# A change to a kernel

A Trainium2 kernel in raw Bass. Each change is traced through the code before it is run; then its result is given, and at the end why.

## The inputs

From the reference program:

~~~python
kernel_name = 'mk_decoder_preln_d1_seqx_r8_652bb2'
~~~

The reference program's inputs, by name, type and shape:

~~~text
x: float32 [16, 128, 128]
ctx_1024: float32 [16, 128, 128]
L0_attn_W_in: float32 [812, 128]
L0_attn_dt_bias: float32 [4]
L0_attn_B_norm_w: float32 [128]
L0_attn_C_norm_w: float32 [128]
L0_attn_B_bias: float32 [4, 128]
L0_attn_C_bias: float32 [4, 128]
L0_attn_D_param: float32 [4]
L0_attn_out_norm_w: float32 [256]
L0_attn_W_out: float32 [128, 256]
L0_xattn_W_Q: float32 [16, 128, 8]
L0_xattn_W_K: float32 [16, 128, 8]
L0_xattn_W_V: float32 [16, 128, 8]
L0_xattn_g_w: float32 [128, 128]
L0_xattn_g_b: float32 [128]
L0_xattn_out_w: float32 [128, 128]
L0_xattn_out_b: float32 [128]
L0_ffn_w1: float32 [512, 128]
L0_ffn_conv_w: float32 [512, 1, 3]
L0_ffn_conv_b: float32 [512]
L0_ffn_w2: float32 [128, 512]
~~~

## The kernel

This version passes the check below. Parts that the changes do not touch are left out, as marked.

~~~python
from contextlib import ExitStack
import numpy as np
import concourse.bass as bass
from concourse import mybir
F32 = mybir.dt.float32
BF16 = mybir.dt.bfloat16
ALU = mybir.AluOpType
ACT = mybir.ActivationFunctionType
AX = mybir.AxisListType
B, S, D = 16, 128, 128
QUAD = 4
NQ = B // QUAD
H = 4
HD = 64
DI = H * HD
ROT = 32
XH = 16
XE = D // XH
DH = 512
HC = DH // 128
SM = 3 * H + ROT + 2 * H
EPS = 1e-5
A_FLOOR = 1e-4
MAGIC = 1.5 * 2.0 ** 23
PI = float(np.nextafter(np.float32(np.pi), np.float32(0)))
NF = 2 * ROT + 1
def bass_decoder_block(nc, a, out):
    with ExitStack() as ctx:
        def sb(name, shape, dt=F32):
            return ctx.enter_context(nc.sbuf_tensor(name, shape, dt))
        def sem(name):
            return ctx.enter_context(nc.semaphore(name))
        bank = [ctx.enter_context(nc.psum_tensor(f"bank{i}", [128, 512], F32)) for i in range(8)]
        x = sb("x", [128, B, D])
        zv = sb("zv", [128, B, 2 * DI])
        bcs = sb("bcs", [128, B, 2 * D + SM])
# ... lines 37 to 164 left out
        names = """
# ... lines 166 to 168 left out
            dots_ready eps_ready eps_set ex_ready extra_psum extra_ready extra_w f_psum featT_psum
            featT_ready gate_ready gb_ready gram_psum grs_ready gstd_ready gth_ready gv_ready
            gvar_ready hT_psum h_psum h_scale h_small hc1_ready hc2_ready hc_ready hdq_ready
            hqT_psum hqT_ready hro_ready hsl_ready hsum_ready hth_ready kbd_ready kcm_ready kq_ready
# ... lines 173 to 184 left out
        def quads(eng, body):
            body(0, True)
            with eng.Fori(1, NQ) as g:
                body(g, False)
        def skewed(eng, start, body):
            start()
            body(0, True, False)
            with eng.Fori(1, NQ - 1) as g:
                body(g, False, False)
            body(NQ - 1, False, True)
        def held(eng, semaphore, value, first):
            if not first:
                eng.wait_ge(semaphore, value)
        def due(eng, semaphore, value):
            if not isinstance(value, int) or value > 0:
                eng.wait_ge(semaphore, value)
        def begun(n):
            return not isinstance(n, int) or n >= 0
        def bank0_order(first, last):
            order = []
            for i in range(QUAD + 2):
                if i < QUAD and not last:
                    order.append(("norm", i))
                if i >= 2 and not first:
                    order.append(("sum", i - 2))
                if 1 <= i <= QUAD and not first:
                    order.append(("gated", i - 1))
            return order
        def bank0_reads(kind, i, g, first, last):
            before = QUAD if first else 2 * QUAD + 3 * QUAD * (g - 1)
            return before + bank0_order(first, last).index((kind, i)) + 1
        BANK0_TAIL = 2 * QUAD + 3 * QUAD * (NQ - 2) + 2 * QUAD
        def pair_swapped(bank_, lo, step):
            return bass.AP(bank_, lo + 1, [[512, 128], [step, 2], [2, 64], [-1, 2]])
        CB, CC, CD, CA, CT, C1, C2, CG = 0, D, 2 * D, 2 * D + H, 2 * D + 2 * H, 2 * D + 3 * H, 2 * D + 4 * H, 2 * D + 5 * H
        WB = 2 * D + SM
# ... lines 221 to 239 left out
            def load_context(g, first):
                if first:
                    sp_.wait_ge(s["mb_ready"], 1)
                for b in range(QUAD):
                    held(sp_, s["kv_psum"], QUAD * g + b - 3, first)
                    sp_.dma_start(ctxq[:, b, :], a["ctxT"][:, bass.ds(QUAD * g + b, 1), :]).then_inc(s_ctx[b], 16)
            quads(sp_, load_context)
            out_r = out.rearrange("b s d -> s b d")
            def store(g, first):
                sp_.wait_ge(s["xo_ready"], QUAD * g + QUAD)
                sp_.dma_start(out_r[:, bass.ds(QUAD * g, QUAD), :], xo[:, :, :]).then_inc(s["stored"], 16)
# ... lines 251 to 254 left out
        def _(gp):
            gp.memset(ones[:, :], 1.0).then_inc(s["memset_done"], 1)
            gp.memset(feat[:, :, 2 * ROT:NF], 1.0).then_inc(s["memset_done"], 1)
            def keep_normed(g, first):
                for b in range(QUAD):
                    n = QUAD * g + b
                    gp.wait_ge(s["xnT_ready"], n + 1)
                    gp.tensor_copy(xnT_all[:, n, :], xnT[:, b, :]).then_inc(s["xnT_kept"], 1)
            quads(gp, keep_normed)
            def fetch_normed(g, first):
                for b in range(QUAD):
                    n = QUAD * g + b
                    if b == 0 and first:
                        gp.wait_ge(s["bcs_psum"], B)
                        gp.wait_ge(s["xnT_kept"], B)
                    held(gp, s["big_psum"], n - 3, first)
                    gp.tensor_copy(xnT[:, b, :], xnT_all[:, n, :]).then_inc(s["xnT_fetched"], 1)
# ... lines 272 to 303 left out
            def xpos_sum(n, b, first):
                gp.wait_ge(s["qk_t"], 2 * n + 2)
                held(gp, s["qkt_ready"], n - 3, first)
                held(gp, s["kcm_ready"], 3 * (n - 3), first)
                gp.tensor_tensor(qk[:, b], qk1[:, b], qk2[:, b], ALU.add).then_inc(s["qk_ready"], 1)
            def gate_bias(n, b, first):
                gp.wait_ge(s["gv_ready"], n + 1)
                held(gp, s["gate_ready"], n - 3, first)
                gp.tensor_tensor(gb[:, b, :], gv[:, b, 0, :], g_b[:, :], ALU.add).then_inc(s["gb_ready"], 1)
            head_of = hm[:, :].unsqueeze(1).unsqueeze(3).broadcast_to([128, 4, 4, 32])
            def spread_queries(n, b, first):
                gp.wait_ge(s["qkt_ready"], n + 1)
                held(gp, s["out_psum"], n - 1, first and b < 2)
                gp.tensor_tensor(qexp[:, b % 2], qkt[:, b % 2, 0, :].rearrange("p (g u) -> p g u", g=4).unsqueeze(2)
                                 .broadcast_to([128, 4, 4, 32]), head_of, ALU.mult).then_inc(s["qexp_ready"], 1)
            def squares(n, b, first):
                gp.wait_ge(s["cen_ready"], n + 1)
                held(gp, s["gvar_ready"], n - 3, first)
                gp.tensor_tensor(csq[:, b, :], cen[:, n, :], cen[:, n, :], ALU.mult).then_inc(s["csq_ready"], 1)
            def retention_start():
                gp.wait_ge(s["gram_psum"], B)
                gp.memset(kbd[:, :, :, :, :], 0.0).then_inc(s["blocks_zero"], 1)
                gp.memset(mbd[:, :, :, :, :], 0.0).then_inc(s["blocks_zero"], 1)
                gp.wait_ge(s["o_psum"], B)
                gp.memset(kcm[:, :, :, :, :], 0.0).then_inc(s["blocks_zero"], 1)
                gp.memset(vbd[:, :, :, :, :], 0.0).then_inc(s["blocks_zero"], 1)
                gp.wait_ge(s["w2_loaded"], W2)
                for b in range(QUAD):
                    xpos_sum(b, b, True)
                    gate_bias(b, b, True)
            def gated(n, g, b, chunk_products):
                gp.wait_ge(s["xn2_ready"], n + 1)
                gp.wait_ge(s["ln_stats"], B + n + 1)
                gp.tensor_tensor(x[:, n, :], x[:, n, :], o_b[:, :], ALU.add).then_inc(s["xb_ready"], 1)
                gp.wait_ge(s["grs_ready"], g + 1)
                gp.wait_ge(s["csq_ready"], n + 1)
                c3 = cen[:, n, :].rearrange("p (h e) -> p h e", h=XH)
                gp.tensor_tensor(c3, c3, grs[:, n, :].unsqueeze(2).broadcast_to([128, XH, XE]), ALU.mult)\
                    .then_inc(s["rn_ready"], 1)
                gp.wait_ge(s["rn_ready"], n + 1)
                gp.wait_ge(s["gate_ready"], n + 1)
                gp.wait_ge(s["out_psum"], chunk_products)
                gp.tensor_tensor(rg[:, b, :], cen[:, n, :], gate[:, n, :], ALU.mult).then_inc(s["rg_ready"], 1)
            def retention(g, first, last):
                for i in range(QUAD + 3):
                    n = QUAD * g + i
                    if i < QUAD:
                        spread_queries(n, i, first)
                    if 1 <= i <= QUAD and not first:
                        gated(n - 1 - QUAD, g - 1, i - 1, n - 1)
                    if i >= 3:
                        squares(n - 3, i - 3, first)
                    if i >= 3 and not last:
                        xpos_sum(n + QUAD - 3, i - 3, False)
                        gate_bias(n + QUAD - 3, i - 3, False)
            skewed(gp, retention_start, retention)
            for b in range(QUAD):
                gated(B - QUAD + b, NQ - 1, b, B)
        @block.scalar
        def _(act):
            act.wait_ge(s["ln_mv"], 1)
            act.wait_ge(s["eps_ready"], 1)
            act.activation(std[:, 0, :], mv[:, 0, :, 1], ACT.Sqrt, bias=eps[:, 0:1]).then_inc(s["ln_std"], 1)
            act.wait_ge(s["extra_psum"], 1)
            act.activation(w_bcs[:, C1:CG], bank[6][:, 0:2 * H], ACT.Copy).then_inc(s["extra_ready"], 1)
            act.wait_ge(s["const_psum"], 1)
            act.activation(hbc[:, :], bank[7][:, 0:H], ACT.Copy).then_inc(s["const_ready"], 1)
            def xnT_copy(n, b, first):
                act.wait_ge(s["xnT_psum"], n + 1)
                held(act, s["bcs_psum"], n - 3, first)
                held(act, s["xnT_kept"], n - 3, first)
                act.activation(xnT[:, b, :], bank[b % 2][:, 0:S], ACT.Copy).then_inc(s["xnT_ready"], 1)
            def bc_squares(n, b, first):
                act.wait_ge(s["bcs_ready"], n + 1)
                held(act, s["bc_sq"], 2 * n - 6, first)
                act.activation(junk[:, b, 0, :], bcs[:, n, CB:CB + D], ACT.Square,
                               accum_out=ssq[:, n, 0:1]).then_inc(s["bc_sq"], 1)
                act.activation(junk[:, b, 1, :], bcs[:, n, CC:CC + D], ACT.Square,
                               accum_out=ssq[:, n, 1:2]).then_inc(s["bc_sq"], 1)
            def project_start():
                for b in range(QUAD):
                    xnT_copy(b, b, True)
            def project(g, first, last):
                for b in range(QUAD):
                    n = QUAD * g + b
                    if not last:
                        xnT_copy(n + QUAD, b, False)
                    bc_squares(n, b, first)
            skewed(act, project_start, project)
            act.wait_ge(s["bc_sq"], 2 * B)
            act.activation(bcstd[:, :, :], ssq[:, :, :], ACT.Sqrt, bias=eps[:, 0:1], scale=1.0 / D).then_inc(s["bc_std"], 1)
# ... lines 395 to 399 left out
            def gate_and_values(g, first):
                for b in range(QUAD):
                    n = QUAD * g + b
                    act.wait_ge(s["big_psum"], n + 1)
                    act.activation(zv[:, n, :], bank[4 + b % 2][:, :], ACT.Copy).then_inc(s["zv_ready"], 1)
# ... lines 405 to 418 left out
            def turned(g, first):
                for b in range(QUAD):
                    n = QUAD * g + b
                    act.wait_ge(s["rotT_psum"], n + 1)
                    act.activation(rotT[:, :, n, :], bank[b % 2][:, 0:2 * S].rearrange("p (k s) -> p k s", k=2),
                                   ACT.Copy).then_inc(s["rotT_ready"], 1)
            quads(act, turned)
            def turned_values(n, b):
                act.wait_ge(s["ygT_psum"], n + 1)
                due(act, s["o_psum"], n - 1)
                act.activation(ygT[:, b % 2].rearrange("p i s -> p (i s)"), bank[0][:, 0:2 * S], ACT.Copy)\
                    .then_inc(s["ygT_ready"], 1)
            def out_kept(n):
                act.wait_ge(s["o_psum"], n + 1)
                act.activation(osum[:, n, :], bank[1][:, 0:D], ACT.Copy).then_inc(s["o_kept"], 1)
            def y_norm(g):
                act.wait_ge(s["y_sq"], QUAD * g + QUAD)
                act.activation(ystd[:, bass.ds(QUAD * g, QUAD)], ssy[:, bass.ds(QUAD * g, QUAD)], ACT.Sqrt,
                               bias=eps[:, 0:1], scale=1.0 / DI).then_inc(s["y_std"], 1)
# ... lines 438 to 471 left out
            def xn2T_copy(n, b, first):
                act.wait_ge(s["xn2T_psum"], n + 1)
                held(act, s["qg_psum"], n - 3, first)
                act.activation(xnT[:, b, :], bank[0][:, 0:S], ACT.Copy).then_inc(s["bank0_read"], 1)
            def gate_values(n, b, first):
                act.wait_ge(s["qk_t"], 2 * n + 2)
                held(act, s["state_psum"], n - 3, first)
                held(act, s["vbd_ready"], 4 * (n - 3), first)
                held(act, s["gb_ready"], n - 3, first)
                act.activation(gv[:, b], bass.AP(bank[2 + b % 2], D, [[512, 128], [2 * D, 2], [1, D]]),
                               ACT.Copy).then_inc(s["gv_ready"], 1)
            def retention_start():
                for i in range(QUAD + 1):
                    if i < QUAD:
                        xn2T_copy(i, i, True)
                    if i >= 1:
                        gate_values(i - 1, i - 1, True)
            def block_operands(n, b, first):
                act.wait_ge(s["qk_ready"], n + 1)
                if first and b == 0:
                    act.wait_ge(s["blocks_zero"], 4)
                held(act, s["state_psum"], n - 1, first and b < 2)
                k_tok, v_tok = (t.rearrange("p (g u) -> p g u", g=4) for t in (qk[:, b, 1, :], gv[:, b, 1, :]))
                for c in range(1, 4):
                    act.activation(kcm[0:32 * c, b % 2, :, c, :], k_tok[0:32 * c], ACT.Copy).then_inc(s["kcm_ready"], 1)
                act.wait_ge(s["qkt_ready"], n + 1)
                held(act, s["sim_psum"], n - 1, first and b < 2)
                k_chan = qkt[:, b % 2, 1, :].rearrange("p (g u) -> p g u", g=4)
                for c in range(4):
                    r = slice(32 * c, 32 * c + 32)
                    act.activation(kbd[r, b % 2, :, c, :], k_chan[r], ACT.Copy).then_inc(s["kbd_ready"], 1)
                held(act, s["out_psum"], n - 1, first and b < 2)
                for c in range(4):
                    r = slice(32 * c, 32 * c + 32)
                    act.activation(vbd[r, b % 2, :, c, :], v_tok[r], ACT.Copy).then_inc(s["vbd_ready"], 1)
            def gate_tanh(n, b, first):
                act.wait_ge(s["gb_ready"], n + 1)
                held(act, s["gate_ready"], n - 3, first)
                act.activation(gth[:, b, :], gb[:, b, :], ACT.Tanh, scale=0.5).then_inc(s["gth_ready"], 1)
            def states(n, b):
                act.wait_ge(s["state_psum"], n + 1)
                for c in range(4):
                    act.activation(mbd[32 * c:32 * c + 32, b % 2, :, c, :],
                                   bass.AP(bank[5], 32 * c * 512, [[512, 32], [128 + 32, 4], [1, 32]]),
                                   ACT.Copy).then_inc(s["mbd_ready"], 1)
            def group_deviation(g):
                act.wait_ge(s["gvar_ready"], QUAD * g + QUAD)
                act.activation(gstd[:, bass.ds(QUAD * g, QUAD), :], gvar[:, bass.ds(QUAD * g, QUAD), :], ACT.Sqrt,
                               bias=eps[:, 0:1], scale=1.0 / XE).then_inc(s["gstd_ready"], 1)
            def gated_turned(n, b, chunk_products):
                act.wait_ge(s["rgT_psum"], n + 1)
                act.wait_ge(s["out_psum"], chunk_products)
                act.activation(rgT[:, b, :], bank[0][:, S:2 * S], ACT.Copy).then_inc(s["bank0_read"], 1)
            def sum_kept(n, b):
                act.wait_ge(s["xo_psum"], n + 1)
                act.wait_ge(s["ln_stats"], B + QUAD + n - QUAD + 1)
                act.activation(xo[:, b, :], bank[0][:, 2 * S:2 * S + D], ACT.Copy).then_inc(s["bank0_read"], 1)
            def retention(g, first, last):
                for i in range(QUAD + 2):
                    n = QUAD * g + i
                    if 1 <= i <= QUAD:
                        states(n - 1, i - 1)
                    if i < QUAD and not last:
                        xn2T_copy(n + QUAD, i, False)
                    if i < QUAD:
                        block_operands(n, i, first)
                        gate_tanh(n, i, first)
                    if i == 0 and not first:
                        group_deviation(g - 1)
                    if i >= 2 and not last:
                        gate_values(n + QUAD - 2, i - 2, False)
                    if i >= 2 and not first:
                        sum_kept(n - 2 - QUAD, i - 2)
                    if 1 <= i <= QUAD and not first:
                        gated_turned(n - 1 - QUAD, i - 1, n)
            skewed(act, retention_start, retention)
            group_deviation(NQ - 1)
            for b in range(QUAD + 1):
                if b < QUAD:
                    gated_turned(B - QUAD + b, b, B)
                if b >= 1:
                    sum_kept(B - QUAD + b - 1, b - 1)
            act.wait_ge(s["ln_mv"], 3)
            act.activation(std[:, 2, :], mv[:, 2, :, 1], ACT.Sqrt, bias=eps[:, 0:1]).then_inc(s["ln_std"], 1)
            def rounded_in(g, first):
                for b in range(QUAD):
                    act.wait_ge(s["qs_ready"], g + 1)
                    held(act, s["xd_ready"], QUAD * g + b - 3, first)
                    act.activation(xr[:, b, :], x3[:, b, :], ACT.Identity, scale=qs[:, b:b + 1],
                                   bias=eps[:, 2:3]).then_inc(s["xr_ready"], 1)
            def xdT_copy(g):
                act.wait_ge(s["xdT_psum"], g + 1)
                act.activation(xdT[:, bass.ds(QUAD * g, QUAD), :].rearrange("p b s -> p (b s)"), bank[0][:, :],
                               ACT.Copy).then_inc(s["xdT_ready"], 1)
            def quantise(g, first, last):
                if not last:
                    rounded_in(g + 1, False)
                xdT_copy(g)
            skewed(act, lambda: rounded_in(0, True), quantise)
            def conv_middle(g, c, first):
                m = HC * g + c
                act.wait_ge(s["h_psum"], m + 1)
                held(act, s["hsl_ready"], m - 3, first)
                act.activation(hcv[:, c].rearrange("p b s -> p (b s)"), bank[2 + c % 2][:, :], ACT.Identity,
                               scale=cw[:, c, 1:2], bias=cw[:, c, 3:4]).then_inc(s["hc_ready"], 1)
            def silu_tanh(g, c, first):
                m = HC * g + c
                act.wait_ge(s["hc2_ready"], m + 1)
                held(act, s["hsl_ready"], m - 3, first)
                act.activation(hth[:, c], hcv[:, c], ACT.Tanh, scale=0.5).then_inc(s["hth_ready"], 1)
            def rounded_hidden(n, b, first):
                act.wait_ge(s["h_scale"], n + 1)
                held(act, s["hqT_psum"], n - 1, first and b < 2)
                act.activation(hro[:, b % 2, :], bank[4 + b][:, :], ACT.Identity, scale=hr2[:, b:b + 1],
                               bias=eps[:, 2:3]).then_inc(s["hro_ready"], 1)
            def hidden_turned(n, b, first):
                act.wait_ge(s["hqT_psum"], n + 1)
                held(act, s["f_psum"], n - 1, first and b < 2)
                act.activation(hqT[:, b % 2].rearrange("p c s -> p (c s)"), bank[0][:, :], ACT.Identity,
                               bias=eps[:, 3:4]).then_inc(s["hqT_ready"], 1)
            def ffn_start():
                for i in range(HC + 1):
                    if i < HC:
                        conv_middle(0, i, True)
                    if i >= 1:
                        silu_tanh(0, i - 1, True)
            def ffn(g, first, last):
                for i in range(QUAD + 1):
                    if i < HC and not last:
                        conv_middle(g + 1, i, False)
                    if i < QUAD:
                        rounded_hidden(QUAD * g + i, i, first)
                    if i >= 1:
                        if not last:
                            silu_tanh(g + 1, i - 1, False)
                        hidden_turned(QUAD * g + i - 1, i - 1, first)
            skewed(act, ffn_start, ffn)
        @block.vector
        def _(ve):
            count = [0]
            def link(ins):
                count[0] += 1
                ins.then_inc(s["small"], 1)
                ve.wait_ge(s["small"], count[0])
            def linked(ins, semaphore, value):
                ins.then_inc(semaphore, 1)
                ve.wait_ge(semaphore, value)
            def stats(layer, n):
                ve.bn_stats(st[:, n, :], x[:, n, :]).then_inc(s["ln_stats"], 1)
            def mean_var(layer):
                ve.wait_ge(s["ln_stats"], B * (layer + 1))
                link(ve.tensor_tensor(ma[:, 0], st[:, :, 1], st[:, :, 4], ALU.add))
                link(ve.tensor_tensor(ma[:, 1], st[:, :, 1], st[:, :, 4], ALU.subtract))
                link(ve.tensor_tensor(ma[:, 2], st[:, :, 2], st[:, :, 5], ALU.add))
                link(ve.tensor_scalar(mv[:, layer, :, 0], ma[:, 0], 0.5, None, ALU.mult))
                link(ve.scalar_tensor_tensor(out=ma[:, 3], in0=ma[:, 1], scalar=D / 4.0, in1=ma[:, 1], op0=ALU.mult,
                                             op1=ALU.mult))
                link(ve.tensor_tensor(ma[:, 0], ma[:, 2], ma[:, 3], ALU.add))
                ve.tensor_scalar(mv[:, layer, :, 1], ma[:, 0], 1.0 / D, None, ALU.mult).then_inc(s["ln_mv"], 1)
            def recip_std(layer):
                ve.wait_ge(s["ln_std"], layer + 1)
                link(ve.reciprocal(rstd[:, layer, :], std[:, layer, :]))
            def normed(dst, layer, n):
                return ve.tensor_scalar(dst, x[:, n, :], mv[:, layer, n, 0:1], rstd[:, layer, bass.ds(n, 1)],
                                        ALU.subtract, ALU.mult)
# ... lines 637 to 650 left out
            def xn1(n, b, first):
                held(ve, s["xnT_psum"], n - 3, first)
                normed(xn[:, b, :], 0, n).then_inc(s["xn_ready"], 1)
            def project_start():
                for b in range(QUAD):
                    xn1(b, b, True)
            def project(g, first, last):
                for b in range(QUAD):
                    n = QUAD * g + b
                    if not last:
                        xn1(n + QUAD, b, False)
                    ve.wait_ge(s["bcs_psum"], n + 1)
                    ve.tensor_copy(bcs[:, n, :], bank[2 + b % 2][:, 0:WB]).then_inc(s["bcs_ready"], 1)
            skewed(ve, project_start, project)
            ve.wait_ge(s["w1_loaded"], W1)
            ve.wait_ge(s["bcs_ready"], B)
# ... lines 667 to 758 left out
            def y_factor(g):
                ve.wait_ge(s["y_std"], g + 1)
                linked(ve.reciprocal(yr[:, bass.ds(QUAD * g, QUAD)], ystd[:, bass.ds(QUAD * g, QUAD)]), s["yr_ready"], g + 1)
            def first_sum(n):
                ve.wait_ge(s["o_kept"], n + 1)
                linked(ve.scalar_tensor_tensor(out=x[:, n, :], in0=osum[:, n, :], scalar=yr[:, bass.ds(n, 1)], in1=x[:, n, :],
                                               op0=ALU.mult, op1=ALU.add), s["x1_ready"], n + 1)
                stats(1, n)
# ... lines 767 to 824 left out
            def xn2(n, b, first):
                held(ve, s["xn2T_psum"], n - 3, first)
                normed(xn[:, b, :], 1, n).then_inc(s["xn2_ready"], 1)
            def xpos(n, b, first):
                ve.wait_ge(s["kv_psum"], n + 1)
                held(ve, s["qk_ready"], n - 3, first)
                q_k = bass.AP(bank[2 + b % 2], 0, [[512, 128], [2 * D, 2], [1, D]])
                ve.tensor_tensor(qk1[:, b], q_k, xc[...], ALU.mult).then_inc(s["qk_t"], 1)
                ve.tensor_tensor(qk2[:, b].rearrange("p k (e r) -> p k e r", r=2), pair_swapped(bank[2 + b % 2], 0, 2 * D),
                                 xs[...].rearrange("p k (e r) -> p k e r", r=2), ALU.mult).then_inc(s["qk_t"], 1)
            def retention_start():
                for b in range(QUAD):
                    xn2(b, b, True)
                for b in range(QUAD):
                    xpos(b, b, True)
            head_of = hm[:, :].unsqueeze(1).unsqueeze(3).broadcast_to([128, 4, 4, 32])
            def to_channels(n, b, first):
                ve.wait_ge(s["qk_ready"], n + 1)
                held(ve, s["qexp_ready"], n - 1, first and b < 2)
                held(ve, s["kbd_ready"], 4 * (n - 1), first and b < 2)
                ve.transpose(qkt[:, b % 2].rearrange("p k d -> p (k d)"), qk[:, b].rearrange("p k d -> p (k d)"))\
                    .then_inc(s["qkt_ready"], 1)
            def scores(n, b, first):
                ve.wait_ge(s["sim_psum"], n + 1)
                held(ve, s["out_psum"], n - 1, first and b < 2)
                ve.tensor_tensor(sim[:, b % 2].rearrange("p g c u -> p (g c) u"),
                                 bank[(1, 4)[b % 2]][:, :].rearrange("p (g u) -> p g u", u=32),
                                 cmask[:, :].unsqueeze(1).broadcast_to([128, 16, 32]), ALU.mult).then_inc(s["sim_ready"], 1)
            def collect(n, b, first):
                ve.wait_ge(s["out_psum"], n + 1)
                linked(ve.tensor_tensor(ex[:, b % 2], bank[6 + b % 2][:, :].rearrange("p (g c u) -> p g c u", g=4, c=4),
                                        head_of, ALU.mult), s["ex_ready"], n + 1)
                linked(ve.tensor_reduce(hsum[:, b % 2], ex[:, b % 2].rearrange("p g c u -> p g u c"), AX.X, ALU.add),
                       s["hsum_ready"], n + 1)
                held(ve, s["cen_ready"], n - 3, first)
                linked(ve.transpose(ret[:, b, :], hsum[:, b % 2].rearrange("p g u -> p (g u)")), s["ret_ready"], n + 1)
                r3 = ret[:, b, :].rearrange("p (h e) -> p h e", h=XH)
                linked(ve.tensor_reduce(rsum[:, b, :], r3, AX.X, ALU.add), s["rsum_ready"], n + 1)
                ve.scalar_tensor_tensor(out=cen[:, n, :].rearrange("p (h e) -> p h e", h=XH),
                                        in0=rsum[:, b, :].unsqueeze(2).broadcast_to([128, XH, XE]), scalar=-1.0 / XE,
                                        in1=r3, op0=ALU.mult, op1=ALU.add).then_inc(s["cen_ready"], 1)
            def doubled_gate(n, b):
                ve.wait_ge(s["gth_ready"], n + 1)
                ve.scalar_tensor_tensor(out=gate[:, n, :], in0=gth[:, b, :], scalar=1.0, in1=gb[:, b, :],
                                        op0=ALU.add, op1=ALU.mult).then_inc(s["gate_ready"], 1)
            def variance(n, b):
                ve.wait_ge(s["csq_ready"], n + 1)
                ve.tensor_reduce(gvar[:, n, :], csq[:, b, :].rearrange("p (h e) -> p h e", h=XH), AX.X, ALU.add)\
                    .then_inc(s["gvar_ready"], 1)
            def group_factor(g):
                ve.wait_ge(s["gstd_ready"], g + 1)
                ve.reciprocal(grs[:, bass.ds(QUAD * g, QUAD), :], gstd[:, bass.ds(QUAD * g, QUAD), :])\
                    .then_inc(s["grs_ready"], 1)
            def second_sum(n, b, reads):
                ve.wait_ge(s["bank0_read"], reads)
                ve.wait_ge(s["xb_ready"], n + 1)
                linked(ve.tensor_tensor(x[:, n, :], xo[:, b, :], x[:, n, :], ALU.add), s["x2_ready"], n + 1)
                stats(2, n)
            def retention(g, first, last):
                for i in range(QUAD + 3):
                    n = QUAD * g + i
                    if i == 1 and not first:
                        group_factor(g - 1)
                    if i < QUAD:
                        to_channels(n, i, first)
                    if 1 <= i <= QUAD:
                        scores(n - 1, i - 1, first)
                    if i < QUAD and not last:
                        xn2(n + QUAD, i, False)
                    if 2 <= i < QUAD + 2 and not last:
                        xpos(n + QUAD - 2, i - 2, False)
                    if 1 <= i <= QUAD:
                        doubled_gate(n - 1, i - 1)
                    if 2 <= i < QUAD + 2:
                        collect(n - 2, i - 2, first)
                    if i >= 3:
                        variance(n - 3, i - 3)
                        if not first:
                            second_sum(n - 3 - QUAD, i - 3, bank0_reads("sum", i - 3, g, first, last))
            skewed(ve, retention_start, retention)
            group_factor(NQ - 1)
            for b in range(QUAD):
                second_sum(B - QUAD + b, b, BANK0_TAIL + 2 * b + (3 if b < QUAD - 1 else 2))
            mean_var(2)
            recip_std(2)
            def magnitudes(g, first):
                for b in range(QUAD):
                    n = QUAD * g + b
                    held(ve, s["xr_ready"], n - 3, first)
                    normed(x3[:, b, :], 2, n).then_inc(s["x3_ready"], 1)
                ve.wait_ge(s["x3_ready"], QUAD * g + QUAD)
                linked(ve.tensor_reduce(am[...], x3[...], AX.X, ALU.max, apply_absolute_value=True), s["q_small"], 2 * g + 1)
                held(ve, s["xd_ready"], QUAD * g, first)
                linked(ve.tensor_scalar(dq[...], am[...], 1e-5, 1.0 / 127.0, ALU.max, ALU.mult), s["q_small"], 2 * g + 2)
                ve.reciprocal(qs[...], dq[...]).then_inc(s["qs_ready"], 1)
            def stepped(g, first):
                for b in range(QUAD):
                    n = QUAD * g + b
                    ve.wait_ge(s["xr_ready"], n + 1)
                    held(ve, s["xdT_psum"], g, first)
                    ve.tensor_scalar(xd[:, b, :], xr[:, b, :], MAGIC, dq[:, b:b + 1], ALU.subtract, ALU.mult)\
                        .then_inc(s["xd_ready"], 1)
            def quantise(g, first):
                magnitudes(g, first)
                stepped(g, first)
            quads(ve, quantise)
            def conv_sides(g, c):
                m = HC * g + c
                ve.wait_ge(s["hc_ready"], m + 1)
                hp = bank[2 + c % 2][:, :].rearrange("p (b s) -> p b s", b=QUAD)
                linked(ve.scalar_tensor_tensor(out=hcv[:, c, :, 1:S], in0=hp[:, :, 0:S - 1], scalar=cw[:, c, 0:1],
                                               in1=hcv[:, c, :, 1:S], op0=ALU.mult, op1=ALU.add), s["hc1_ready"], m + 1)
                ve.scalar_tensor_tensor(out=hcv[:, c, :, 0:S - 1], in0=hp[:, :, 1:S], scalar=cw[:, c, 2:3],
                                        in1=hcv[:, c, :, 0:S - 1], op0=ALU.mult, op1=ALU.add).then_inc(s["hc2_ready"], 1)
            def doubled_silu(g, c, first):
                m = HC * g + c
                ve.wait_ge(s["hth_ready"], m + 1)
                held(ve, s["hT_psum"], QUAD * g, first)
                ve.scalar_tensor_tensor(out=hsl[:, c], in0=hth[:, c], scalar=1.0, in1=hcv[:, c],
                                        op0=ALU.add, op1=ALU.mult).then_inc(s["hsl_ready"], 1)
            def hidden_scale(n, b, first):
                ve.wait_ge(s["hT_psum"], n + 1)
                linked(ve.tensor_reduce(hm1[:, b:b + 1], bank[4 + b][:, :], AX.X, ALU.max, apply_absolute_value=True),
                       s["h_small"], 2 * n + 1)
                linked(ve.tensor_scalar(hm2[:, b:b + 1], hm1[:, b:b + 1], 2e-5, 1.0 / 127.0, ALU.max, ALU.mult),
                       s["h_small"], 2 * n + 2)
                held(ve, s["hro_ready"], n - 3, first)
                ve.reciprocal(hr2[:, b:b + 1], hm2[:, b:b + 1]).then_inc(s["h_scale"], 1)
                held(ve, s["xo_ready"], n - 3, first)
                ve.tensor_scalar(hdq[:, b:b + 1], hm2[:, b:b + 1], wsc[:, 0:1], None, ALU.mult).then_inc(s["hdq_ready"], 1)
            def final_sum(n, g, b, first):
                ve.wait_ge(s["f_psum"], n + 1)
                ve.wait_ge(s["hdq_ready"], n + 1)
                if b == 0:
                    held(ve, s["stored"], 16 * g, first)
                ve.scalar_tensor_tensor(out=xo[:, b, :], in0=bank[1][:, 0:D], scalar=hdq[:, b:b + 1], in1=x[:, n, :],
                                        op0=ALU.mult, op1=ALU.add).then_inc(s["xo_ready"], 1)
            def ffn_start():
                for i in range(HC + 1):
                    if i < HC:
                        conv_sides(0, i)
                    if i >= 1:
                        doubled_silu(0, i - 1, True)
            def ffn(g, first, last):
                for i in range(QUAD + 2):
                    if i < QUAD:
                        hidden_scale(QUAD * g + i, i, first)
                        if not last:
                            conv_sides(g + 1, i)
                    if 1 <= i <= HC and not last:
                        doubled_silu(g + 1, i - 1, False)
                    if i >= 2:
                        final_sum(QUAD * g + i - 2, g, i - 2, first)
            skewed(ve, ffn_start, ffn)
        @block.tensor
        def _(pe):
# ... lines 981 to 986 left out
            def xn_transpose(n, b, first):
                pe.wait_ge(s["xn_ready"], n + 1)
                held(pe, s["xnT_ready"], n - 1, first and b < 2)
                pe.transpose(bank[b % 2][:, 0:S], xn[:, b, :], ident[:, :]).then_inc(s["xnT_psum"], 1)
            def project_start():
                for b in range(QUAD):
                    xn_transpose(b, b, True)
                pe.wait_ge(s["extra_ready"], 1)
            def project(g, first, last):
                for b in range(QUAD):
                    n = QUAD * g + b
                    pe.wait_ge(s["xnT_ready"], n + 1)
                    held(pe, s["bcs_ready"], n - 1, first and b < 2)
                    pe.matmul(bank[2 + b % 2][:, 0:WB], xnT[:, b, :], w_bcs[:, :], start=True, stop=True)\
                        .then_inc(s["bcs_psum"], 1)
                    if not last:
                        xn_transpose(n + QUAD, b, False)
            skewed(pe, project_start, project)
            pe.wait_ge(s["xnT_ready"], B)
            pe.wait_ge(s["w1_loaded"], W1)
            pe.wait_ge(s["bcs_ready"], B)
            pe.matmul(bank[1][:, :], upper[:, :], bcs[:, :, CG:CG + ROT], start=True, stop=True).then_inc(s["ang_psum"], 1)
            def gate_and_values(g, first):
                for b in range(QUAD):
                    n = QUAD * g + b
                    pe.wait_ge(s["xnT_fetched"], n + 1)
                    held(pe, s["zv_ready"], n - 1, first and b < 2)
                    pe.matmul(bank[4 + b % 2][:, :], xnT[:, b, :], w_big[:, :], start=True, stop=True)\
                        .then_inc(s["big_psum"], 1)
# ... lines 1016 to 1036 left out
            def turn(g, first):
                for b in range(QUAD):
                    n = QUAD * g + b
                    pe.wait_ge(s["rot_ready"], 2 * n + 2)
                    if first and b == 0:
                        pe.wait_ge(s["pr_ready"], 1)
                        pe.wait_ge(s["cumb_ready"], 1)
                    held(pe, s["rotT_ready"], n - 1, first and b < 2)
                    pe.transpose(bank[b % 2][:, 0:S], bcn[:, b, 0, :], ident[:, :])
                    pe.transpose(bank[b % 2][:, S:2 * S], bcn[:, b, 1, :], ident[:, :]).then_inc(s["rotT_psum"], 1)
# ... lines 1047 to 1053 left out
            def values_to_channels(n, b):
                pe.wait_ge(s["yg_ready"], n + 1)
                due(pe, s["ygT_ready"], n)
                pe.transpose(bank[0][:, 0:S], yg[:, b % 2, 0:128], ident[:, :])
                pe.transpose(bank[0][:, S:2 * S], yg[:, b % 2, 128:256], ident[:, :]).then_inc(s["ygT_psum"], 1)
            def out_project(n, b):
                pe.wait_ge(s["ygT_ready"], n + 1)
                due(pe, s["o_kept"], n)
                pe.matmul(bank[1][:, 0:D], ygT[:, b % 2, 0, :], w_out[:, 0, :], start=True, stop=False)
                pe.matmul(bank[1][:, 0:D], ygT[:, b % 2, 1, :], w_out[:, 1, :], start=False, stop=True)\
                    .then_inc(s["o_psum"], 1)
            def core(g, first):
# ... lines 1066 to 1074 left out
                for i in range(QUAD + 1):
                    if i < QUAD:
                        b, n = i, QUAD * g + i
                        bk = bank[4 + b % 2]
                        held(pe, s["dec_ready"], n - 1, first and b < 2)
                        pe.matmul(bk[:, :], identb[:, :], negb[...].rearrange("p h t -> p (h t)"), start=True, stop=False,
                                  skip_group_check=True)
                        for h in range(H):
                            pe.matmul(bk[:, h * S:h * S + S], selb[:, h, :], cumT[:, n, :], start=False, stop=False,
                                      skip_group_check=True)
                        pe.matmul(bk[:, :], cumT[:, n, :], nindb[...].rearrange("p h t -> p (h t)"), start=False, stop=True,
                                  skip_group_check=True).then_inc(s["decay_psum"], 1)
                        pe.wait_ge(s["kq_ready"], 2 * H * g + 2 * H)
# ... lines 1088 to 1114 left out
            def xn2_transpose(n, b, reads):
                pe.wait_ge(s["xn2_ready"], n + 1)
                due(pe, s["bank0_read"], reads)
                pe.transpose(bank[0][:, 0:S], xn[:, b, :], ident[:, :]).then_inc(s["xn2T_psum"], 1)
            def qkgv(n, b, g, first, reads):
                pe.wait_ge(s["bank0_read"], reads)
                held(pe, s["gv_ready"], n - 1, first and b < 2)
                pe.matmul(bank[2 + b % 2][:, 0:2 * D], xnT[:, b, :], w_q[:, 0:2 * D], start=True, stop=True)\
                    .then_inc(s["qg_psum"], 1)
                pe.wait_ge(s_ctx[b], 16 * g + 16)
                pe.matmul(bank[2 + b % 2][:, 2 * D:4 * D], ctxq[:, b, :], w_q[:, 2 * D:4 * D], start=True, stop=True)\
                    .then_inc(s["kv_psum"], 1)
            def retention_start():
                for i in range(QUAD + 1):
                    if i < QUAD:
                        xn2_transpose(i, i, i)
                    if i >= 1:
                        qkgv(i - 1, i - 1, 0, True, i)
            def out_product(n, b, first):
                pe.wait_ge(s["sim_ready"], n + 1)
                pe.wait_ge(s["vbd_ready"], 4 * n + 4)
                pe.wait_ge(s["mbd_ready"], 4 * n + 4)
                held(pe, s["ex_ready"], n - 1, first and b < 2)
                for j in range(4):
                    o = bank[6 + b % 2][:, j * 128:j * 128 + 128]
                    pe.matmul(o, vbd[:, b % 2, j].rearrange("p c u -> p (c u)"),
                              sim[:, b % 2, j].rearrange("p c u -> p (c u)"), start=True, stop=False)
                    mm = pe.matmul(o, mbd[:, b % 2, j].rearrange("p c u -> p (c u)"),
                                   qexp[:, b % 2, j].rearrange("p c u -> p (c u)"), start=False, stop=True)
                mm.then_inc(s["out_psum"], 1)
            def states_and_scores(n, b, first):
                pe.wait_ge(s["kcm_ready"], 3 * n + 3)
                held(pe, s["mbd_ready"], 4 * n, first and b == 0)
                for j in range(4):
                    mm = pe.matmul(bank[5][:, j * 128:j * 128 + 128], kcm[:, b % 2, j].rearrange("p c u -> p (c u)"),
                                   gv[:, b, 1, :], start=True, stop=True)
                mm.then_inc(s["state_psum"], 1)
                pe.wait_ge(s["kbd_ready"], 4 * n + 4)
                pe.wait_ge(s["qexp_ready"], n + 1)
                held(pe, s["sim_ready"], n - 1, first and b < 2)
                for j in range(4):
                    mm = pe.matmul(bank[(1, 4)[b % 2]][:, j * 128:j * 128 + 128],
                                   kbd[:, b % 2, j].rearrange("p c u -> p (c u)"),
                                   qexp[:, b % 2, j].rearrange("p c u -> p (c u)"), start=True, stop=True)
                mm.then_inc(s["sim_psum"], 1)
            def gated_turn(n, b, reads):
                pe.wait_ge(s["rg_ready"], n + 1)
                pe.wait_ge(s["bank0_read"], reads)
                pe.transpose(bank[0][:, S:2 * S], rg[:, b, :], ident[:, :]).then_inc(s["rgT_psum"], 1)
            def second_product(n, b, turned, reads):
                pe.wait_ge(s["bank0_read"], turned)
                pe.wait_ge(s["bank0_read"], reads)
                pe.matmul(bank[0][:, 2 * S:2 * S + D], rgT[:, b, :], w_xo[:, :], start=True, stop=True)\
                    .then_inc(s["xo_psum"], 1)
            def retention(g, first, last):
                def reads(kind, j):
                    return bank0_reads(kind, j, g, first, last)
                for i in range(QUAD + 2):
                    n = QUAD * g + i
                    if i < QUAD and not last:
                        xn2_transpose(n + QUAD, i, reads("norm", i) - 1)
                    if 1 <= i <= QUAD:
                        out_product(n - 1, i - 1, first)
                    if i < QUAD:
                        states_and_scores(n, i, first)
                    if i >= 2 and not first:
                        second_product(n - 2 - QUAD, i - 2, reads("gated", i - 2), reads("sum", i - 2) - 1)
                    if 1 <= i <= QUAD and not last:
                        qkgv(n + QUAD - 1, i - 1, g + 1, False, reads("norm", i - 1))
                    if 1 <= i <= QUAD and not first:
                        gated_turn(n - 1 - QUAD, i - 1, reads("gated", i - 1) - 1)
            pe.wait_ge(s["wxo_ready"], 1)
            skewed(pe, retention_start, retention)
            gated_turn(B - QUAD, 0, BANK0_TAIL)
            for b in range(1, QUAD + 1):
                if b < QUAD:
                    gated_turn(B - QUAD + b, b, BANK0_TAIL + 2 * b - 1)
                done = BANK0_TAIL + 2 * b - (1 if b < QUAD else 1)
                second_product(B - QUAD + b - 1, b - 1, done, done + (1 if b < QUAD else 0))
            pe.wait_ge(s["w_tern"], 2)
            def quantise(g, first):
                held(pe, s["xdT_ready"], g, first)
                for b in range(QUAD):
                    pe.wait_ge(s["xd_ready"], QUAD * g + b + 1)
                    tr = pe.transpose(bank[0][:, b * S:b * S + S], xd[:, b, :], ident[:, :])
                tr.then_inc(s["xdT_psum"], 1)
            quads(pe, quantise)
            def hidden(g, c, first):
                if c == 0:
                    pe.wait_ge(s["xdT_ready"], g + 1)
                held(pe, s["hc2_ready"], HC * g + c - 1, first and c < 2)
                pe.matmul(bank[2 + c % 2][:, :], w1[:, c * 128:c * 128 + 128],
                          xdT[:, bass.ds(QUAD * g, QUAD), :].rearrange("p b s -> p (b s)"),
                          start=True, stop=True).then_inc(s["h_psum"], 1)
            def hidden_to_tokens(n, b, g, first):
                if b == 0:
                    pe.wait_ge(s["hsl_ready"], HC * g + HC)
                held(pe, s["hro_ready"], n - 3, first)
                for c in range(HC):
                    tr = pe.transpose(bank[4 + b][:, c * 128:c * 128 + 128], hsl[:, c, b, :], ident[:, :])
                tr.then_inc(s["hT_psum"], 1)
            def rounded_back(n, b, first):
                pe.wait_ge(s["hro_ready"], n + 1)
                held(pe, s["hqT_ready"], n, first and b == 0)
                for c in range(HC):
                    tr = pe.transpose(bank[0][:, c * 128:c * 128 + 128], hro[:, b % 2, c * 128:c * 128 + 128], ident[:, :])
                tr.then_inc(s["hqT_psum"], 1)
            def ffn_out(n, b, first):
                pe.wait_ge(s["hqT_ready"], n + 1)
                held(pe, s["xo_ready"], n, first and b == 0)
                for c in range(HC):
                    mm = pe.matmul(bank[1][:, 0:D], hqT[:, b % 2, c, :], w2b[:, c, :], start=(c == 0), stop=(c == HC - 1))
                mm.then_inc(s["f_psum"], 1)
            def ffn_start():
                for c in range(HC):
                    hidden(0, c, True)
            def ffn(g, first, last):
                n = QUAD * g
                hidden_to_tokens(n, 0, g, first)
                if not last:
                    hidden(g + 1, 0, False)
                hidden_to_tokens(n + 1, 1, g, first)
                hidden_to_tokens(n + 2, 2, g, first)
                if not last:
                    hidden(g + 1, 1, False)
                hidden_to_tokens(n + 3, 3, g, first)
                for i in range(QUAD + 1):
                    if i < QUAD:
                        rounded_back(n + i, i, first)
                    if i < 2 and not last:
                        hidden(g + 1, 2 + i, False)
                    if i >= 1:
                        ffn_out(n + i - 1, i - 1, first)
            skewed(pe, ffn_start, ffn)
def constants():
    i = np.arange(128)
# ... lines 1251 to 1279 left out
def kernel(**inputs):
# ... lines 1281 to 1312 left out
    arrays.update({k: v.astype(_ml.bfloat16) for k, v in const_b.items()})
    nc = _bacc.Bacc("TRN2", target_bir_lowering=False, num_devices=1)
    feeds, aps = {}, {}
    for name, v in arrays.items():
        v = _np.ascontiguousarray(v)
        feeds[f"in_{name}_dram"] = v
        aps[name] = nc.dram_tensor(f"in_{name}_dram", v.shape, _mybir.dt.from_np(v.dtype), kind="ExternalInput").ap()
    out = nc.dram_tensor("out_0_dram", (B, S, D), F32, kind="ExternalOutput").ap()
# ... lines 1321 to 1324 left out
~~~

## The check

Each version is built for the chip and then run in the instruction-level simulator with its race detector on. The run must end, and the outputs must be finite and agree with the reference within bounds. A version can fail by a data race, a semaphore race, a deadlock, NaN or inf, wrong values, a read of memory that it has not written, or a refusal by the build. The simulator fills memory that was never written with NaN and refuses most reads of bytes that still belong to an earlier tile.

## Change 1, to the kernel above

~~~diff
--- before.py
+++ after.py
@@ -331,6 +331,7 @@
                 for b in range(QUAD):
                     xpos_sum(b, b, True)
                     gate_bias(b, b, True)
+                spread_queries(0, 0, True)
             def gated(n, g, b, chunk_products):
                 gp.wait_ge(s["xn2_ready"], n + 1)
                 gp.wait_ge(s["ln_stats"], B + n + 1)
@@ -347,12 +348,14 @@
             def retention(g, first, last):
                 for i in range(QUAD + 3):
                     n = QUAD * g + i
-                    if i < QUAD:
-                        spread_queries(n, i, first)
+                    if i + 1 < QUAD:
+                        spread_queries(n + 1, i + 1, first)
+                    if i == QUAD and not last:
+                        spread_queries(n, 0, False)
                     if 1 <= i <= QUAD and not first:
                         gated(n - 1 - QUAD, g - 1, i - 1, n - 1)
-                    if i >= 3:
-                        squares(n - 3, i - 3, first)
+                    if 2 <= i < QUAD + 2:
+                        squares(n - 2, i - 2, first)
                     if i >= 3 and not last:
                         xpos_sum(n + QUAD - 3, i - 3, False)
                         gate_bias(n + QUAD - 3, i - 3, False)
@@ -500,6 +503,7 @@
                 for c in range(4):
                     r = slice(32 * c, 32 * c + 32)
                     act.activation(kbd[r, b % 2, :, c, :], k_chan[r], ACT.Copy).then_inc(s["kbd_ready"], 1)
+                act.wait_ge(s["gv_ready"], n + 1)
                 held(act, s["out_psum"], n - 1, first and b < 2)
                 for c in range(4):
                     r = slice(32 * c, 32 * c + 32)
@@ -526,25 +530,35 @@
                 act.wait_ge(s["xo_psum"], n + 1)
                 act.wait_ge(s["ln_stats"], B + QUAD + n - QUAD + 1)
                 act.activation(xo[:, b, :], bank[0][:, 2 * S:2 * S + D], ACT.Copy).then_inc(s["bank0_read"], 1)
+            def chunk_operands(n, b, first):
+                block_operands(n, b, first)
+                gate_tanh(n, b, first)
             def retention(g, first, last):
                 for i in range(QUAD + 2):
                     n = QUAD * g + i
-                    if 1 <= i <= QUAD:
-                        states(n - 1, i - 1)
                     if i < QUAD and not last:
                         xn2T_copy(n + QUAD, i, False)
-                    if i < QUAD:
-                        block_operands(n, i, first)
-                        gate_tanh(n, i, first)
+                    if i + 1 < QUAD:
+                        chunk_operands(n + 1, i + 1, first)
+                    if i == QUAD and not last:
+                        chunk_operands(n, 0, False)
                     if i == 0 and not first:
                         group_deviation(g - 1)
                     if i >= 2 and not last:
                         gate_values(n + QUAD - 2, i - 2, False)
+                    if i + 1 < QUAD:
+                        states(n + 1, i + 1)
+                    if i == QUAD and not last:
+                        states(n, 0)
                     if i >= 2 and not first:
                         sum_kept(n - 2 - QUAD, i - 2)
                     if 1 <= i <= QUAD and not first:
                         gated_turned(n - 1 - QUAD, i - 1, n)
-            skewed(act, retention_start, retention)
+            def retention_begin():
+                retention_start()
+                chunk_operands(0, 0, True)
+                states(0, 0)
+            skewed(act, retention_begin, retention)
             group_deviation(NQ - 1)
             for b in range(QUAD + 1):
                 if b < QUAD:
@@ -880,28 +894,33 @@
                 ve.wait_ge(s["xb_ready"], n + 1)
                 linked(ve.tensor_tensor(x[:, n, :], xo[:, b, :], x[:, n, :], ALU.add), s["x2_ready"], n + 1)
                 stats(2, n)
+            def retention_begin():
+                retention_start()
+                to_channels(0, 0, True)
             def retention(g, first, last):
                 for i in range(QUAD + 3):
                     n = QUAD * g + i
+                    if i + 1 < QUAD:
+                        to_channels(n + 1, i + 1, first)
+                    if i == QUAD and not last:
+                        to_channels(n, 0, False)
+                    if i < QUAD:
+                        scores(n, i, first)
                     if i == 1 and not first:
                         group_factor(g - 1)
-                    if i < QUAD:
-                        to_channels(n, i, first)
-                    if 1 <= i <= QUAD:
-                        scores(n - 1, i - 1, first)
                     if i < QUAD and not last:
                         xn2(n + QUAD, i, False)
                     if 2 <= i < QUAD + 2 and not last:
                         xpos(n + QUAD - 2, i - 2, False)
+                    if i < QUAD:
+                        doubled_gate(n, i)
                     if 1 <= i <= QUAD:
-                        doubled_gate(n - 1, i - 1)
-                    if 2 <= i < QUAD + 2:
-                        collect(n - 2, i - 2, first)
+                        collect(n - 1, i - 1, first)
                     if i >= 3:
                         variance(n - 3, i - 3)
                         if not first:
                             second_sum(n - 3 - QUAD, i - 3, bank0_reads("sum", i - 3, g, first, last))
-            skewed(ve, retention_start, retention)
+            skewed(ve, retention_begin, retention)
             group_factor(NQ - 1)
             for b in range(QUAD):
                 second_sum(B - QUAD + b, b, BANK0_TAIL + 2 * b + (3 if b < QUAD - 1 else 2))
@@ -1173,18 +1192,23 @@
                     n = QUAD * g + i
                     if i < QUAD and not last:
                         xn2_transpose(n + QUAD, i, reads("norm", i) - 1)
-                    if 1 <= i <= QUAD:
-                        out_product(n - 1, i - 1, first)
                     if i < QUAD:
-                        states_and_scores(n, i, first)
+                        out_product(n, i, first)
+                    if i + 1 < QUAD:
+                        states_and_scores(n + 1, i + 1, first)
+                    if i == QUAD and not last:
+                        states_and_scores(n, 0, False)
                     if i >= 2 and not first:
                         second_product(n - 2 - QUAD, i - 2, reads("gated", i - 2), reads("sum", i - 2) - 1)
                     if 1 <= i <= QUAD and not last:
                         qkgv(n + QUAD - 1, i - 1, g + 1, False, reads("norm", i - 1))
                     if 1 <= i <= QUAD and not first:
                         gated_turn(n - 1 - QUAD, i - 1, reads("gated", i - 1) - 1)
+            def retention_begin():
+                retention_start()
+                states_and_scores(0, 0, True)
             pe.wait_ge(s["wxo_ready"], 1)
-            skewed(pe, retention_start, retention)
+            skewed(pe, retention_begin, retention)
             gated_turn(B - QUAD, 0, BANK0_TAIL)
             for b in range(1, QUAD + 1):
                 if b < QUAD:
~~~

### Trace

1. The hunks in order:
   - GpSimd start adds `spread_queries(0, 0, True)`: qexp slot 0, qkt, `qexp_ready`.
   - GpSimd `retention` spreads chunk n+1 at i, and the next group's chunk 0 at i = 4. `squares` moves one trip earlier (csq, `csq_ready`).
   - `block_operands` gains `act.wait_ge(s["gv_ready"], n + 1)`.
   - ScalarE: `chunk_operands` and `states` now run one chunk ahead (kcm, kbd, vbd, gth, mbd, bank 5), with chunk 0 in `retention_begin`.
   - VectorE: `to_channels` is one chunk ahead. `scores`, `doubled_gate` and `collect` are one trip earlier (qkt, sim, banks 1/4, 6/7, gate, cen).
   - TensorE: `out_product(n)` is at i, `states_and_scores(n+1)` after it, and chunk 0 at start.

2. Coverage of indices. In group g, trips i = 0..2 take chunks 4g+1..4g+3. Trip i = 4 has n = 4g+4 and takes slot 0 unless last. The start takes chunk 0. Chunks 0..15 therefore each occur once, in order, on all four engines. Chunk 4 is called with `first` False, so its holds run: `spread_queries(4)` waits `out_psum >= 3`. Slot parity holds, as 4g+4 uses b = 0. Counts such as `3 * n + 3` and `4 * n + 4` keep their meaning.

3. Start. Does it close a cycle?
   - TensorE, `states_and_scores(0)`: needs `kcm_ready` 3, `kbd_ready` 4, `qexp_ready` 1.
   - ScalarE, after its own `gate_values` 0..3, runs `chunk_operands(0)`: `qk_ready` 1, `blocks_zero` 4, `qkt_ready` 1, `gb_ready` 1.
   - VectorE runs xn2 0..3 and xpos 0..3, then `to_channels(0)` on `qk_ready` 1.
   - GpSimd runs its four sums and biases, then the spread on `qkt_ready` 1. `gate_bias(3)` needs `gv_ready` 4, from ScalarE before its chunk 0. xpos(3) needs `kv_psum` 4, from TensorE's `retention_start`.
   
   `states(0, 0)` needs `state_psum` 1, which is raised before TensorE waits for kbd. Every arrow points backwards.

4. Middle group g = 1, trip 0.
   - VectorE: `to_channels(5)` has `qk_ready` 6 from the previous GpSimd i = 4. `scores(4)` has `sim_psum` 5 from TensorE's previous i = 4. Then xn2(8).
   - TensorE: transpose of 8, then `out_product(4)` on `sim_ready` 5, `vbd_ready` 20, `mbd_ready` 20 (`states(4)`, previous i = 4) and `ex_ready` 3 (collect(2)). Then `states_and_scores(5)`.
   - ScalarE: bank 0 copy of 8, then `chunk_operands(5)` on `qkt_ready` 6, `out_psum` 4, `sim_psum` 4. `group_deviation(0)` needs `gvar_ready` 4, from VectorE's previous i = 6. `states(5)` follows.
   
   No engine needs a later instruction of a waiting partner.

5. Trips 1 to 3.
   - `scores(5)` needs `sim_psum` 6 from TensorE i = 0, and `group_factor(0)` needs `gstd_ready` 1 from ScalarE i = 0.
   - GpSimd `gated(0)` at i = 1 needs `grs_ready` 1. VectorE gives that before anything from TensorE's `gated_turn(0)`.
   - At i = 2 ScalarE runs chunk 7, then `gate_values(8)` on `qk_t` 18. xpos(8), VectorE i = 2, needs `kv_psum` 9, from TensorE i = 1.
   - `squares(4)` at GpSimd i = 2 has collect(4) from VectorE i = 1, and variance(4) follows at VectorE i = 3.
   - At i = 3 `out_product(7)` needs `ex_ready` 6 from collect(5), VectorE i = 2. `qkgv(10)` needs `gv_ready` 9, done at ScalarE i = 2.
   
   All are met.

6. Trip 4, the tightest: could chunk 8 wait on its own inputs?
   - `chunk_operands(8)` needs `qk_ready` 9: `xpos_sum(8)` is at GpSimd i = 3, after `squares(5)`, whose collect(5) is at VectorE i = 2.
   - `gb_ready` 9 is also at GpSimd i = 3, with `gv_ready` 9 from ScalarE i = 2.
   - `qkt_ready` 9 comes from VectorE i = 4, first in that trip.
   - `spread_queries(8)` stands before `gated(3)` and needs `out_psum` 7, met at i = 2.
   - `gate_values(10)` sits before `states(8)` and needs xpos(10), hence `kv_psum` 11 from TensorE i = 3.
   
   No cycle appears. In the last group this branch is skipped.

7. Bank 0 order. `bank0_order` lists norm, sum, gated within a trip. ScalarE still issues `xn2T_copy`, `sum_kept`, `gated_turned` in that order, and other ScalarE work does not raise `bank0_read`. Counts used by TensorE and VectorE stand.

8. Is mbd overwritten while `out_product(n-2)` reads it? `states` has no hold of its own. It still follows `chunk_operands` of the same n, whose vbd hold waits `out_psum >= n - 1`, so product n-2 is complete. Bank 5 is guarded by `mbd_ready, 4 * n`: with n = 5 the wait is 20, all four copies of chunk 4. The zeroing memset is covered by `blocks_zero` 4 at chunk 0.

9. Other slots.
   - qkt for n is held by `qexp_ready >= n-1` and `kbd_ready >= 4(n-1)`, both readers of n-2.
   - qexp, kcm, kbd, vbd and sim keep holds naming the reader of n-2.
   - Banks 1/4 are held by `sim_ready`, 6/7 by `ex_ready`.
   - csq, gb and gth keep their n-3 holds.
   - gv: vbd now reads after an explicit `gv_ready >= n+1`, and the rewrite waits on `state_psum`, `vbd_ready` and `gb_ready` of n-4.

10. Orders that rest on indirect waits could shift.
    - rg slot b: `gated(m)` waits `out_psum >= 4g+i-1`. For i = 2 that is product 4g at TensorE (g,0), after `gated_turn` of (g-1,2). For i = 1 it is product 4g-1, now at (g-1,3), still after (g-1,1). The Trainium skill states that TensorE matmuls complete in program order.
    - rgT: `out_psum >= 4g+i` names a product at (g,i-1), after `second_product` at (g-1,i+1).
    - xo: `sum_kept` has a weak `ln_stats` wait, but ScalarE (g,0) already waited `qkt_ready` of VectorE (g,0), after every linked `second_sum` of g-1.
    - In the tail, `gvar_ready` 16 covers the first three. `sum_kept(15)` follows `grs_ready` 4 through `gated`, `gated_turn` and `second_product`; `group_factor(3)` follows `second_sum(11)`.

11. Entry from the preceding phase: `core` is partly left out. Chunk 0's work keeps its place after each engine's `retention_start`, and GpSimd's waits for `o_psum` B and `w2_loaded` still precede the chain. TensorE's first writes to banks 1 and 5 follow ScalarE's kcm and kbd increments, issued after `out_kept`. No operand, dtype or shape is new.

12. Weighing. The riskiest new access is the mbd write one chunk ahead; the vbd hold on `out_psum` in the same chunk's `block_operands` closes it. The trip-4 wait chain resolves with real values. Nothing certain or possible was found, so the forecast is a pass.

Verdict before the run: it passes the check (chance of passing: 91 in 100).

### Result

The version passed the check.

## Why change 1 passed

A near version failed with a data race:

~~~text
RaceCondition: Single-core race (core 0)
READ(bcs) without proper synchronization with prior op WRITE(bcs) which is Activation instruction #253, but this READ is only synchronized with Activation instructions through #252.
Prior Instruction I-1658 : ACT Activation wait:S[gb_ready]>=1 out=[dt.float32@bcs_set+3072:[[4928, 128], [1, 256]]] in=[dt.float32@bank2_set+128:[[512, 128], [256, 2], [1, 128]], 0, 1, 0] func=ActivationFunctionType.Copy  update:S[gv_ready]++1
[cut]
~~~

From that version to this one:

~~~diff
--- before.py
+++ after.py
@@ -504,4 +504,5 @@
                     r = slice(32 * c, 32 * c + 32)
                     act.activation(kbd[r, b % 2, :, c, :], k_chan[r], ACT.Copy).then_inc(s["kbd_ready"], 1)
+                act.wait_ge(s["gv_ready"], n + 1)
                 held(act, s["out_psum"], n - 1, first and b < 2)
                 for c in range(4):
~~~

The easiest place to break is `block_operands`, where ScalarE copies `v_tok`, a view of `gv[:, b, 1, :]`, into `vbd` after `gate_values` wrote it on the same engine. The checker's message shows that issue order alone is not accepted. A semaphore chain or an explicit drain must cover the write.

The near version lacks only `act.wait_ge(s["gv_ready"], n + 1)`. The named write waits `gb_ready >= 1`, which is `n - 3` for n = 4, so it is `gate_values(4)`. The unnamed read is likely the `vbd` copy of chunk 4, now issued at i = 4 of group 0. Its `qkt_ready` wait reaches VectorE's `to_channels(4)`. Before that VectorE had run `xpos(5)` (`kv_psum >= 6`, whose `qkgv(5)` waited only `gv_ready >= 4`) and `doubled_gate(3)`, which covers `gate_tanh(3)`, the ScalarE instruction just before `gate_values(4)`. That fits "only synchronized with Activation instructions through #252".

In the older kernel `to_channels(4)` ran in group 1, after `xpos(6)`. That needed `kv_psum >= 7`, and `qkgv(6)` held `gv_ready >= 5`, which covered the write. Moving the chunk ahead removed that cover, and the added wait replaces it.

On a chip. No chip run of this version is shown, and a pass in the simulator leaves that open.

The trace in hindsight. The forecast was right. Step 9 decided it: "vbd now reads after an explicit `gv_ready >= n+1`". It did not derive why the wait became necessary, namely that the early `to_channels` no longer follows `xpos(n+2)`. Step 8's mbd write was ranked riskiest, while the near run broke at the `gv` read.

Steps 4 to 6 recount correctly, for example `qk_t` 18 and `out_psum` 7. The pass in the simulator settles the deadlock and bank 0 doubts for that checker. Step 11 rested partly on the left-out `core`.

To carry over. When a software-pipelined stage moves one chunk ahead, check each same-engine write and later read for a semaphore chain that still covers it, because the old cover may have run through another engine's later trips.
